# A change to a kernel

A Trainium2 kernel in raw Bass. Each change is traced through the code before it is run; then its result is given, and at the end why.

## The inputs

The reference program's inputs, by name, type and shape:

~~~text
L0_attn_x: float32 [8, 512, 128]
L0_attn_Wq: float32 [128, 128]
L0_attn_bq: float32 [128]
L0_attn_Wk: float32 [128, 128]
L0_attn_bk: float32 [128]
L0_attn_Wv: float32 [128, 128]
L0_attn_bv: float32 [128]
L0_attn_Wl: float32 [128, 128]
L0_attn_bl: float32 [128]
L0_attn_Wo: float32 [128, 128]
L0_attn_bo: float32 [128]
L0_ffn_w_router: float32 [128, 8]
L0_ffn_w1: float32 [8, 128, 512]
L0_ffn_b1: float32 [8, 512]
L0_ffn_w2: float32 [8, 512, 128]
L0_ffn_b2: float32 [8, 128]
L1_attn_W_in: float32 [128, 512]
L1_attn_W_conv: float32 [256, 1, 3]
L1_attn_W_xproj: float32 [256, 96]
L1_attn_W_dt: float32 [64, 256]
L1_attn_b_dt: float32 [256]
L1_attn_W_out: float32 [256, 128]
L1_attn_ln_g: float32 [256]
L1_attn_ln_b: float32 [256]
L1_ffn_router_w: float32 [128, 16]
L1_ffn_gate_w: float32 [16, 128, 64]
L1_ffn_up_w: float32 [16, 128, 64]
L1_ffn_down_w: float32 [16, 64, 128]
L1_ffn_shared_gate_w: float32 [128, 128]
L1_ffn_shared_up_w: float32 [128, 128]
L1_ffn_shared_down_w: float32 [128, 128]
~~~

## The kernel

This version passes the check below. Parts that the changes do not touch are left out, as marked.

~~~python
from contextlib import ExitStack
import concourse.bass as bass
from concourse import mybir
ALU = mybir.AluOpType
ACT = mybir.ActivationFunctionType
F32 = mybir.dt.float32
F32R = mybir.dt.float32r
BF16 = mybir.dt.bfloat16
AX_X = mybir.AxisListType.X
P = 128
B, T, E = 8, 512, 128
TILES = T // P
# ... lines 13 to 15 left out
PAIRS = NE1 // 2
# ... lines 17 to 28 left out
class Chain:
# ... lines 30 to 37 left out
    def end(self):
        assert self.k == self.per, (self.k, self.per)
def build(nc, a, out, phases=PHASES):
    nc.disable_value_cache = True
    with ExitStack() as ctx:
# ... lines 43 to 46 left out
        bank = [ctx.enter_context(nc.psum_tensor(f"bank{i}", [P, 512], F32)) for i in range(8)]
        x_res = sb("x_res", [P, B * TILES, E])
        xnT = [sb(f"xnT{i}", [P, T]) for i in range(2)]
        xn = sb("xn", [P, TILES, E])
        staged = [sb(f"staged{i}", [P, 2, HID]) for i in range(2)]
        wr0 = sb("wr0", [P, NE0])
        gate_up = sb("gate_up", [P, 2, PAIRS + 1, P])
        down_w = sb("down_w", [P, PAIRS, E])
        sh_d = sb("sh_d", [P, E])
# ... lines 56 to 69 left out
        w_out = sb("w_out", [P, DC, E])
# ... lines 71 to 92 left out
        def view(rows, cols, dt=F32, until=None):
            mem["count"] += 1
            return (until or mem[mem["now"]]).enter_context(nc.sbuf_tensor(f"shared{mem['count']}", [rows, cols], dt))[:, :]
# ... lines 96 to 120 left out
        def norm_a(v, f, b):
# ... lines 122 to 133 left out
            chain.end()
# ... lines 135 to 140 left out
        def norm_c(v, f, b):
# ... lines 142 to 144 left out
            for i in range(TILES):
                last = nc.vector.tensor_scalar(xn[:, i, :], x[:, i, :], mv[:, i, 0:1], rs_y[:, i:i + 1], ALU.subtract, ALU.mult)
# ... lines 147 to 153 left out
        def norm_act(f, par):
            nc.scalar.wait_ge(xnT_ps, f + 1)
            nc.scalar.copy(xnT[par][:], bank[7][:]).then_inc(xnT_ready, 1)
# ... lines 157 to 159 left out
        def sequences(eng, body, c0=0):
# ... lines 161 to 167 left out
        def load_weights(q):
            r1 = lambda v: v.rearrange("(o n) -> o n", o=1)
            weights = [
# ... lines 171 to 176 left out
                (down_w[:], a["L1_ffn_down_w"].rearrange("(j t) f o -> (t f) j o", t=2)),
# ... lines 178 to 188 left out
        def moe_phase(n, kind):
# ... lines 190 to 192 left out
            names = ("xh_ready", "xl_ready", "w_hi", "w_lo", "ct_ps", "ct_sb",
                     "row_loaded", "bc_ready", "up_ready", "act_done", "down_done", "back_ready")
            names += ("hh_ready", "h3_ready", "hl_ready", "y_used", "mixed")
            rt0 = B * sum(p in ("moe0", "moe1") for p in phases[:n]) - c0
            if kind not in moe_sems:
                moe_sems[kind] = {k: sem(f"moe{kind}_{k}") for k in names}
            s = {**moe_sems[kind], **route_sems}
            occ = phases[:n].count(phases[n])
            IT = PAIRS + 1
# ... lines 202 to 205 left out
            tmp = [view(P, T) for _ in range(2)]
            acc = [view(P, T) for _ in range(2)]
            xh, xl = ([view(P, T, F32R) for _ in range(2)] for _ in range(2))
            if kind == 0:
                RING = 2 * HC
                with ExitStack() as gone:
                    hid = [view(P, T, F32, gone) for _ in range(RING)]
                hl = [view(P, T, F32R) for _ in range(RING)]
                hh = [view(P, T, F32R) for _ in range(RING)]
                wh, wl_ = (view(P, NE0 * 2 * HID, F32R).rearrange("p (e k h) -> p e k h", e=NE0, k=2) for _ in range(2))
            else:
                hid = [view(P, T) for _ in range(5)]
                silu = [view(P, T) for _ in range(2)]
                gh, gl = (view(P, 2 * IT * P, F32R).rearrange("p (k j m) -> p k j m", k=2, j=IT) for _ in range(2))
# ... lines 220 to 240 left out
            def coef_act(b):
                nc.scalar.wait_ge(s["ct_ps"], b + 1)
                need(nc.scalar, s["row_loaded"], 16 * ROW_DMAS * b)
                nc.scalar.copy(coefT[0:ne, :], bank[6][0:ne, :]).then_inc(s["ct_sb"], 1)
            z, q, r, sel, th = (m[:, :, 0:ne] for m in (lg, rt_a, rt_b, rt_c, rt_th))
            def router_a(v, b):
# ... lines 247 to 252 left out
                nc.vector.tensor_tensor(z, ps, wide(rt_m), ALU.subtract).then_inc(s["z_ready"], 1)
# ... lines 254 to 266 left out
            def router_c(v, b, chain):
# ... lines 268 to 274 left out
                chain.end()
# ... lines 276 to 284 left out
            def pool1(b, par, first_, last_):
# ... lines 286 to 288 left out
                for e in range(PAIRS):
                    need(nc.gpsimd, s["hid_ready"], PAIRS * (b - 1) + e + 1)
                    nc.gpsimd.nop(nofuse=True)
                    nc.gpsimd.partition_broadcast(coefB[:, e, :], row[0:1, 8 + e, :]).then_inc(s["bc_half"], 1)
                    nc.gpsimd.wait_ge(s["bc_half"], PAIRS * b + e + 1)
                    nc.gpsimd.nop(nofuse=True)
                    nc.gpsimd.partition_broadcast(coefB[0:FE, e, :], row[0:1, e, :], channels=FE).then_inc(s["bc_ready"], 1)
            def back_pe(b, par):
# ... lines 297 to 299 left out
                else:
                    nc.tensor.wait_ge(s["acc_ready"], b + 1)
# ... lines 302 to 308 left out
            def hi_lo(out_bank, w_hi, w_lo, x_hi, x_lo, start, stop):
                nc.tensor.matmul(out_bank, w_hi, x_hi, start=start, stop=False)
                nc.tensor.matmul(out_bank, w_hi, x_lo, start=False, stop=False)
                return nc.tensor.matmul(out_bank, w_lo, x_hi, start=False, stop=stop)
            def xh_act(b, par):
                nc.scalar.wait_ge(xnT_ready, f0 + b + 1)
                nc.scalar.copy(xh[par][:], xnT[par][:]).then_inc(s["xh_ready"], 1)
            def xl_dve(v, b, par):
                v.wait_ge(s["xh_ready"], b + 1)
                nc.vector.tensor_tensor(xl[par][:], xnT[par][:], xh[par][:], ALU.subtract).then_inc(s["xl_ready"], 1)
            CH = NE0 * HC
            LAG = RING - 2 if kind == 0 else 0
            def load0(e):
                need(nc.sync, s["w_lo"], NE0 * occ + e - 1)
                nc.sync.dma_start(staged[e % 2][:, 0, :], a["L0_ffn_w1"][e]).then_inc(w_staged[e % 2], 16)
                nc.sync.dma_start(staged[e % 2][:, 1, :].rearrange("p (c o) -> p c o", o=E),
                                  a["L0_ffn_w2"][e].rearrange("(c p) o -> p c o", p=P)).then_inc(w_staged[e % 2], 16)
            def w_hi_act(e):
                nc.scalar.wait_ge(w_staged[e % 2], 32 * (occ * NE0 // 2 + e // 2 + 1))
                nc.scalar.copy(wh[:, e, :, :], staged[e % 2][:]).then_inc(s["w_hi"], 1)
            def w_lo_dve(v, e):
                v.wait_ge(s["w_hi"], NE0 * occ + e + 1)
                nc.vector.tensor_tensor(wl_[:, e, :, :], staged[e % 2][:], wh[:, e, :, :], ALU.subtract).then_inc(s["w_lo"], 1)
            def up0(b, par, k, first_):
# ... lines 333 to 335 left out
                if first_ and c == 0:
                    nc.tensor.wait_ge(s["w_lo"], NE0 * occ + e + 1)
                need(nc.tensor, s["act_done"], CH * b + k - 3)
                cols = slice(c * P, (c + 1) * P)
                hi_lo(bank[k % 4][:], wh[:, e, 0, cols], wl_[:, e, 0, cols], xh[par][:], xl[par][:], True, True).then_inc(s["up_ready"], 1)
            def down0(b, k):
                e, c = k // HC, k % HC
                nc.tensor.wait_ge(s["hl_ready"], CH * b + k + 1)
# ... lines 344 to 346 left out
                hi_lo(bank[4 + e % 2][:], wh[:, e, 1, cols], wl_[:, e, 1, cols], hh[k % RING][:], hl[k % RING][:], c == 0,
                      c == HC - 1).then_inc(s["down_done"], 1)
            def gelu0(b, k):
                e, c = k // HC, k % HC
                nc.scalar.wait_ge(s["up_ready"], CH * b + k + 1)
                need(nc.scalar, s["down_done"], CH * b + k + 1 - RING)
                nc.scalar.activation(hid[k % RING][:], bank[k % 4][:], ACT.Gelu_apprx_tanh,
                                     bias=vecs[:, V_B1 + k:V_B1 + k + 1]).then_inc(s["act_done"], 1)
            def hh_act(b, k):
                e, c = k // HC, k % HC
                nc.scalar.wait_ge(s["act_done"], CH * b + k + 1)
                nc.scalar.copy(hh[k % RING][:], hid[k % RING][:]).then_inc(s["hh_ready"], 1)
            def hl_dve(v, b, k):
                e, c = k // HC, k % HC
                if c < HC - 1:
                    v.wait_ge(s["hh_ready"], (HC - 1) * (NE0 * b + e) + c + 1)
                else:
                    v.wait_ge(s["act_done"], CH * b + k + 1)
                    nc.vector.tensor_copy(hh[k % RING][:], hid[k % RING][:]).then_inc(s["h3_ready"], 1)
                    v.wait_ge(s["h3_ready"], NE0 * b + e + 1)
                nc.vector.tensor_tensor(hl[k % RING][:], hid[k % RING][:], hh[k % RING][:], ALU.subtract).then_inc(s["hl_ready"], 1)
            def combine0(v, b, par, e):
                v.wait_ge(s["down_done"], CH * b + HC * (e + 1))
# ... lines 370 to 380 left out
            def pe0(b, par, first_, last_):
                for k in range(CH):
# ... lines 383 to 385 left out
                    elif not first_:
# ... lines 387 to 397 left out
            def act0(b, par, first_, last_):
                for k in range(CH):
# ... lines 400 to 402 left out
                    if k % HC:
                        hh_act(b, k - 1)
# ... lines 405 to 414 left out
            def dve0(v, b, par, first_, last_):
                for k in range(CH):
                    e, c = k // HC, k % HC
                    hl_dve(v, b, k)
# ... lines 419 to 462 left out
            SPLITS = ((0, 2), (2, IT))
            def g_hi_act():
                for k, (j0, j1) in enumerate(SPLITS):
                    nc.scalar.copy(gh[:, :, j0:j1, :], gate_up[:, :, j0:j1, :]).then_inc(s["w_hi"], 1)
            def g_lo_dve(v, k):
                j0, j1 = SPLITS[k]
                v.wait_ge(s["w_hi"], 2 * occ + k + 1)
                nc.vector.tensor_tensor(gl[:, :, j0:j1, :], gate_up[:, :, j0:j1, :], gh[:, :, j0:j1, :],
                                        ALU.subtract).then_inc(s["w_lo"], 1)
            def up1(b, par, j, first_):
# ... lines 473 to 475 left out
                if first_ and j in (0, 2):
                    nc.tensor.wait_ge(s["w_lo"], 2 * occ + j // 2 + 1)
                need(nc.tensor, s["gated"], IT * b + j - 1)
                hi_lo(bank[2 * q][:], gh[:, 0, j, :], gl[:, 0, j, :], xh[par][:], xl[par][:], True, True)
                hi_lo(bank[2 * q + 1][:], gh[:, 1, j, :], gl[:, 1, j, :], xh[par][:], xl[par][:], True, True).then_inc(s["up_ready"], 1)
            def down1(b, par, j):
                if j == 0:
                    nc.tensor.wait_ge(s["gated"], IT * b + 1)
                    need(nc.tensor, s["acc_ready"], b - 1 if c0 else prior(b))
                else:
                    nc.tensor.wait_ge(s["hid_ready"], PAIRS * b + j)
                w = sh_d[:] if j == 0 else down_w[:, j - 1, :]
                nc.tensor.matmul(bank[4 + par][:], w, hid[slot(j)][:], start=(j == 0), stop=(j == IT - 1)).then_inc(s["down_done"], 1)
            def slot(j):
                return 4 if j == 0 else (j - 1) % 4
            def silu1(b, par, j):
                q = (par + j) % 2
                nc.scalar.wait_ge(s["up_ready"], IT * b + j + 1)
                nc.scalar.activation(silu[q][:], bank[2 * q][:], ACT.Silu).then_inc(s["act_done"], 1)
            def gate1(v, b, par, j):
                q = (par + j) % 2
                v.wait_ge(s["act_done"], IT * b + j + 1)
                if j == 0:
                    need(v, s["down_done"], IT * (b - 1) + 1)
                    nc.vector.scalar_tensor_tensor(out=hid[slot(0)][:], in0=silu[q][:], scalar=0.5, in1=bank[2 * q + 1][:],
                                                   op0=ALU.mult, op1=ALU.mult).then_inc(s["gated"], 1)
                    return
                need(v, s["hid_ready"], PAIRS * b + (j - 2 if j > 2 else 1 - j))
                nc.vector.tensor_tensor(tmp[q][:], silu[q][:], bank[2 * q + 1][:], ALU.mult).then_inc(s["gated"], 1)
            def weigh1(v, b, par, j):
                q = (par + j) % 2
                v.wait_ge(s["gated"], IT * b + j + 1)
                v.wait_ge(s["bc_ready"], PAIRS * b + j)
                need(v, s["down_done"], IT * b + j - (3 if j > 4 else 4))
                nc.vector.tensor_tensor(hid[slot(j)][:], tmp[q][:], coefB[:, j - 1, :], ALU.mult).then_inc(s["hid_ready"], 1)
            def sum1(b, par):
                nc.scalar.wait_ge(s["down_done"], IT * (b + 1))
                nc.scalar.copy(acc[par][:], bank[4 + par][:]).then_inc(s["acc_ready"], 1)
            LAG1 = 3
            def pe1(b, par, first_, last_):
                for j in range(IT):
# ... lines 517 to 519 left out
                    elif not first_:
                        down1(b - 1, 1 - par, IT - LAG1 + j)
# ... lines 522 to 531 left out
            def act1(b, par, first_, last_):
                for j in range(IT):
# ... lines 534 to 546 left out
            def dve1(v, b, par, first_, last_):
                for j in range(IT):
# ... lines 549 to 555 left out
                    elif j == 0 and not first_:
                        weigh1(v, b - 1, 1 - par, IT - 1)
# ... lines 558 to 563 left out
                            norm_c(v, f0 + b + 1, (b + 1) % B)
                    if not last_:
                        if j == 3:
                            xl_dve(v, b + 1, 1 - par)
                        if j == 4:
                            router = router_a(v, b + 1)
                        if j == 5:
                            router_b(router)
                        if j == 6:
                            router_c(v, b + 1, router)
            def tensor(t):
                after_phases(t, n)
                if kind == 1:
                    t.wait_ge(w_loaded, 16 * N_WEIGHTS)
                router_pe(c0, 0)
                sequences(t, pe0 if kind == 0 else pe1, c0)
                if kind == 0:
                    for k in range(LAG):
                        down0(c0 + B - 1, CH - LAG + k)
                else:
                    for j in range(IT - LAG1, IT):
                        down1(c0 + B - 1, 1, j)
                back_pe(c0 + B - 1, 1)
            def scalar(c):
                after_phases(c, n)
                xh_act(c0, 0)
                if kind == 0:
                    w_hi_act(0)
                    w_hi_act(1)
                else:
                    c.wait_ge(w_loaded, 16 * N_WEIGHTS)
                    g_hi_act()
                router_act(c0)
                sequences(c, act0 if kind == 0 else act1, c0)
                if kind == 1:
                    sum1(c0 + B - 1, 1)
            def vector(v):
                after_phases(v, n)
                xl_dve(v, c0, 0)
                if kind == 0:
                    w_lo_dve(v, 0)
                    w_lo_dve(v, 1)
                else:
                    g_lo_dve(v, 0)
                    g_lo_dve(v, 1)
                opening["router"] = router_a(v, c0)
                sequences(v, lambda b, par, f, l: (dve0 if kind == 0 else dve1)(v, b, par, f, l), c0)
                if kind == 0:
                    for e in (NE0 - 2, NE0 - 1):
                        combine0(v, c0 + B - 1, 1, e)
                        mix_dve(v, c0 + B - 1, 1, e)
                else:
                    weigh1(v, c0 + B - 1, 1, IT - 1)
                back_dve(v, c0 + B - 1)
            def gpsimd(g):
                after_phases(g, n)
                sequences(g, pool0 if kind == 0 else pool1, c0)
            def sync(q):
                if kind == 0:
                    load0(0)
                    load0(1)
                    if n == 0:
                        load_x_rest(q)
                after_phases(q, n)
                sequences(q, sync0 if kind == 0 else row_sp, c0)
            return {"tensor": tensor, "scalar": scalar, "vector": vector, "gpsimd": gpsimd, "sync": sync}
        def moe1_phase(n):
            ne, IT, LAG1 = NE1, PAIRS + 1, 3
            occ = phases[:n].count(phases[n])
            c0 = B * occ
            f0 = B * n - c0
            rt0 = B * sum(p in ("moe0", "moe1") for p in phases[:n]) - c0
# ... lines 636 to 642 stand in the diff
            s = {**moe1_sems, **route_sems}
            new_phase()
            coefB = [view(P, PAIRS * T).rearrange("p (e t) -> p e t", e=PAIRS) for _ in range(2)]
            coefT = view(NE1, T)
            silu, tmp, acc = ([view(P, T) for _ in range(2)] for _ in range(3))
            hid = [view(P, T) for _ in range(4)]
# ... lines 649 to 654 stand in the diff
            wide = lambda m: m[:].unsqueeze(2).to_broadcast([P, TILES, ne])
            z, q, r, sel, th = (m[:, :, 0:ne] for m in (lg, rt_a, rt_b, rt_c, rt_th))
            def router_pe(b):
                nc.tensor.wait_ge(xnT_ready, f0 + b + 1)
                for i in range(TILES):
                    last = nc.tensor.matmul(bank[7][:, i * ne:(i + 1) * ne], xnT[b % 2][:, i * P:(i + 1) * P], wr1[:], start=True, stop=True)
                last.then_inc(s["lg_ready"], 1)
            def router_act(b):
                nc.scalar.wait_ge(s["z_ready"], rt0 + b + 1)
                nc.scalar.activation(th, z, ACT.Tanh, scale=0.5).then_inc(s["th_ready"], 1)
            def router_a(v, b):
                chain = Chain(v, rt_chain, RT_STEPS)
                chain.begin(rt0 + b)
                ps = bank[7][:, 0:TILES * ne].rearrange("p (i e) -> p i e", i=TILES)
                v.wait_ge(s["lg_ready"], rt0 + b + 1)
                need(v, s["coef_ready"], rt0 + b)
                chain(nc.vector.tensor_reduce(rt_m[:], ps, AX_X, ALU.max))
                nc.vector.tensor_tensor(z, ps, wide(rt_m), ALU.subtract).then_inc(s["z_ready"], 1)
                v.wait_ge(s["z_ready"], rt0 + b + 1)
                chain(nc.vector.scalar_tensor_tensor(out=q, in0=z, scalar=0.0, in1=first[:, :, 0:ne], op0=ALU.is_equal, op1=ALU.mult))
                chain(nc.vector.tensor_reduce(rt_n[:], q, AX_X, ALU.max))
                chain(nc.vector.tensor_tensor(sel, q, wide(rt_n), ALU.is_equal))
                return chain
            def router_b(chain):
                chain(nc.vector.scalar_tensor_tensor(out=r, in0=sel, scalar=-BIG, in1=z, op0=ALU.mult, op1=ALU.add))
                chain(nc.vector.tensor_reduce(rt_m[:], r, AX_X, ALU.max))
                chain(nc.vector.tensor_tensor(q, r, wide(rt_m), ALU.is_equal))
                chain(nc.vector.tensor_tensor(q, q, first[:, :, 0:ne], ALU.mult))
                chain(nc.vector.tensor_reduce(rt_n[:], q, AX_X, ALU.max))
                chain(nc.vector.tensor_tensor(q, q, wide(rt_n), ALU.is_equal))
                chain(nc.vector.tensor_tensor(sel, q, sel, ALU.add))
            def router_c(v, b, chain):
                v.wait_ge(s["th_ready"], rt0 + b + 1)
                chain(nc.vector.tensor_scalar(r, th, -1.0, 1.0, ALU.mult, ALU.add))
                chain(nc.vector.reciprocal(r, r))
                chain(nc.vector.scalar_tensor_tensor(out=r, in0=th, scalar=1.0, in1=r, op0=ALU.add, op1=ALU.mult))
                chain(nc.vector.tensor_reduce(rt_n[:], r, AX_X, ALU.add))
                chain(nc.vector.reciprocal(rt_m[:], rt_n[:]))
                chain(nc.vector.tensor_tensor(r, r, sel, ALU.mult))
                chain.end()
                need(v, s["ct_ps"], b)
                nc.vector.scalar_tensor_tensor(out=coef[:, :, 0:ne], in0=r, scalar=0.5, in1=wide(rt_m), op0=ALU.mult,
                                               op1=ALU.mult).then_inc(s["coef_ready"], 1)
            def coef_pe(b):
                nc.tensor.wait_ge(s["coef_ready"], rt0 + b + 1)
                need(nc.tensor, s["ct_sb"], b)
                if b - c0 > 2:
                    nc.tensor.wait_ge(x_upd, f0 + b - 2)
                for i in range(TILES):
                    last = nc.tensor.transpose(bank[6][0:ne, i * P:(i + 1) * P], coef[:, i, 0:ne], ident[:])
                last.then_inc(s["ct_ps"], 1)
            def coef_act(b):
                nc.scalar.wait_ge(s["ct_ps"], b + 1)
                need(nc.scalar, s["row_saved"], 16 * b)
                nc.scalar.copy(coefT[:], bank[6][0:ne, :]).then_inc(s["ct_sb"], 1)
            BC = 16 * HALVES
            def coef_sp(b):
                nc.sync.wait_ge(s["ct_sb"], b + 1)
                for g in range(GROUPS):
                    need(nc.sync, s[f"bc_ready{g}"], BC * b)
                nc.sync.dma_start(coef_rows, coefT[:]).then_inc(s["row_saved"], 16)
                nc.sync.wait_ge(s["row_saved"], 16 * (b + 1))
                need(nc.sync, s["weighed"], PAIRS * (b - 1))
                rows = coef_rows.rearrange("(j k) t -> k j t", k=HALVES)
                for g in range(GROUPS):
                    for k in range(HALVES):
                        js = slice(g * PG, (g + 1) * PG)
                        nc.sync.dma_start(coefB[b % 2][k * FE:(k + 1) * FE, js, :],
                                          rows[k][js].unsqueeze(0).to_broadcast([FE, PG, T])).then_inc(s[f"bc_ready{g}"], 16)
            def hi_lo(out_bank, w_hi, w_lo, x_hi, x_lo, start, stop):
                nc.tensor.matmul(out_bank, w_hi, x_hi, start=start, stop=False)
                nc.tensor.matmul(out_bank, w_hi, x_lo, start=False, stop=False)
                return nc.tensor.matmul(out_bank, w_lo, x_hi, start=False, stop=stop)
            def xh_act(b):
                nc.scalar.wait_ge(xnT_ready, f0 + b + 1)
                nc.scalar.copy(xh[b % 2][:], xnT[b % 2][:]).then_inc(s["xh_ready"], 1)
            def xl_dve(v, b):
                v.wait_ge(s["xh_ready"], b + 1)
                nc.vector.tensor_tensor(xl[b % 2][:], xnT[b % 2][:], xh[b % 2][:], ALU.subtract).then_inc(s["xl_ready"], 1)
            def shift_pool(f):
                nc.gpsimd.wait_ge(mv_ready, f + 1)
                nc.gpsimd.tensor_scalar(shift[:], mv[:, :, 0], -1.0, None, ALU.mult)
                norm_b(f)
                nc.gpsimd.wait_ge(rs_ready, f + 1)
                nc.gpsimd.tensor_tensor(shift[:], shift[:], rs_y[:], ALU.mult).then_inc(shift_ready, 1)
            def xn_act(f, b):
                nc.scalar.wait_ge(shift_ready, shift0 + f - f0 - c0 - 1)
                nc.scalar.wait_ge(xnT_ps, f)
                for i in range(TILES):
                    last = nc.scalar.activation(xn[:, i, :], x_of(b)[:, i, :], ACT.Identity, bias=shift[:, i:i + 1],
                                                scale=rs_y[:, i:i + 1])
                last.then_inc(xn_ready, 1)
            def g_hi_act(k):
                j0, j1 = SPLITS[k]
# ... lines 749 to 762 stand in the diff
                last.then_inc(s["up_ready"], 1)
            def silu1(b, j):
                t = IT * b + j
                nc.scalar.wait_ge(s["up_ready"], t + 1)
                nc.scalar.activation(silu[t % 2][:], bank[2 * (t % 2)][:], ACT.Silu).then_inc(s["silu_done"], 1)
            def gate1(v, b, j):
                t = IT * b + j
                v.wait_ge(s["silu_done"], t + 1)
                if j == 0:
                    need(v, s["down_done"], t - 3)
                    nc.vector.scalar_tensor_tensor(out=hid[t % 4][:], in0=silu[t % 2][:], scalar=0.5, in1=bank[2 * (t % 2) + 1][:],
                                                   op0=ALU.mult, op1=ALU.mult).then_inc(s["gated"], 1)
                    return
                need(v, s["weighed"], PAIRS * b + (j - 2 if j > 2 else 1 - j))
                nc.vector.tensor_tensor(tmp[t % 2][:], silu[t % 2][:], bank[2 * (t % 2) + 1][:], ALU.mult).then_inc(s["gated"], 1)
            def weigh1(eng, b, j):
                t = IT * b + j
                eng.wait_ge(s["gated"], t + 1)
                eng.wait_ge(s[f"bc_ready{(j - 1) // PG}"], BC * (b + 1))
                need(eng, s["down_done"], t - 3)
                nc.vector.tensor_tensor(hid[t % 4][:], tmp[t % 2][:], coefB[b % 2][:, j - 1, :], ALU.mult).then_inc(s["weighed"], 1)
            def down1(b, j):
                t = IT * b + j
                if j == 0:
                    nc.tensor.wait_ge(s["gated"], t + 1)
# ... lines 788 to 793 stand in the diff
                nc.scalar.wait_ge(s["down_done"], IT * (b + 1))
                nc.scalar.copy(acc[b % 2][:], bank[4 + b % 2][:]).then_inc(s["acc_ready"], 1)
            def back_pe(b, coefs):
                nc.tensor.wait_ge(s["acc_ready"], b + 1)
                nc.tensor.wait_ge(s["ct_sb"], coefs)
                for i in range(TILES):
                    last = nc.tensor.transpose(bank[6][:, i * P:(i + 1) * P], acc[b % 2][:, i * P:(i + 1) * P], ident[:])
                last.then_inc(s["back_ready"], 1)
            def back_dve(v, b):
                v.wait_ge(s["back_ready"], b + 1)
                nc.vector.tensor_tensor(flat(x_of(b - c0)), bank[6][:], flat(x_of(b - c0)), ALU.add).then_inc(x_upd, 1)
            end = c0 + B
            ahead = lambda b: b + 2 < end or (more and b + 2 == end)
            def tensor(t):
                after_phases(t, n)
                t.wait_ge(w_loaded, 16 * N_WEIGHTS)
                router_pe(c0)
                norm_pe(f0 + c0 + 1)
                for b in range(c0, end):
                    for j in range(IT):
                        up1(b, j)
                        if j >= LAG1:
                            down1(b, j - LAG1)
                        elif b > c0:
                            down1(b - 1, IT - LAG1 + j)
                        if b == c0 and j == 0:
                            coef_pe(b)
                        if j == 0 and b + 1 < end:
                            router_pe(b + 1)
                        if j == 6 and b + 1 < end:
                            coef_pe(b + 1)
                        if j == 7 and b > c0:
                            back_pe(b - 1, min(b + 2, end))
                        if j == 8 and ahead(b):
                            norm_pe(f0 + b + 2)
                for j in range(IT - LAG1, IT):
                    down1(end - 1, j)
                back_pe(end - 1, end)
            def scalar(c):
                after_phases(c, n)
                c.wait_ge(w_loaded, 16 * N_WEIGHTS)
                xh_act(c0)
                g_hi_act(0)
# ... lines 837 to 845 stand in the diff
                            router_act(b + 1)
                        if j == 2 and b + 1 < end:
                            xh_act(b + 1)
                        if j == 4 and b > c0:
                            sum1(b - 1)
                        if j == 6 and ahead(b):
                            xn_act(f0 + b + 2, (b + 2 - c0) % B)
                        if j == 7 and b + 1 < end:
                            coef_act(b + 1)
                        if j == 8 and ahead(b):
                            norm_act(f0 + b + 2, b % 2)
                sum1(end - 1)
            def vector(v):
                after_phases(v, n)
                xl_dve(v, c0)
                g_lo_dve(v, 0)
                chain = router_a(v, c0)
                router_b(chain)
                router_c(v, c0, chain)
# ... lines 865 to 870 stand in the diff
                        if j > 1:
# ... lines 872 to 877 stand in the diff
                            router_b(chain)
                        if j == 3 and b + 1 < end:
                            router_c(v, b + 1, chain)
                        if j == 4 and ahead(b):
                            norm_a(v, f0 + b + 2, (b + 2 - c0) % B)
                        if j == 6 and b + 1 < end:
                            xl_dve(v, b + 1)
                        if j == 8 and b > c0:
                            back_dve(v, b - 1)
                weigh1(v, end - 1, IT - 1)
                back_dve(v, end - 1)
            def gpsimd(g):
                after_phases(g, n)
                norm_b(f0 + c0 + 1)
                for b in range(c0, end):
                    for j in range(IT):
                        if j == 5 and ahead(b):
                            shift_pool(f0 + b + 2)
            def sync(q):
                after_phases(q, n)
                for b in range(c0, end):
                    coef_sp(b)
            return {"tensor": tensor, "scalar": scalar, "vector": vector, "gpsimd": gpsimd, "sync": sync}
        def attn_phase(n):
            f0 = B * n
            names = ("q_ps", "kk_ps", "vv_ps", "k_ps", "v_ps", "q_sb", "kk_sb", "vv_sb", "k_sb", "v_sb", "q_split", "k_split",
                     "q_chain", "k1", "k_rest", "k2", "zero_tile", "zeroed", "m_consts", "qk_ones", "v9_ready", "mx_ready", "mx_read", "m_chain",
                     "m_split", "mT_ps", "mT_sb", "st_ready", "exp_done", "av_done", "o_sb", "oT_ps", "o_tok", "o_chain",
                     "otT_ps", "ot_sb", "z_ready", "x_bo")
            s = {k: sem(f"p{n}_{k}") for k in names}
            saved = {c: sem(f"p{n}_{c}_saved") for c in "qk"}
            ld = [[sem(f"p{n}_qk_loaded{i}{g}") for g in range(H // HG)] for i in range(2)]
            m_ld = [[sem(f"p{n}_m_loaded{i}{g}") for g in range(H // HG)] for i in range(2)]
            new_phase()
            qa = [view(P, H * T, BF16).rearrange("p (h t) -> p h t", h=H) for _ in range(2)]
            ka = [view(P, H * T, BF16).rearrange("p (h t) -> p h t", h=H) for _ in range(2)]
            v_all = view(P, B * TILES * H * (HD + 1)).rearrange("p (n h d) -> p n h d", h=H, d=HD + 1)
            v9 = [view(P, TILES * H * (HD + 1)).rearrange("p (n h d) -> p n h d", h=H, d=HD + 1) for _ in range(2)]
            mneg = view(P, TILES * H).rearrange("p (i h) -> p i h", i=TILES)
            mrest = view(P, TILES * HG).rearrange("p (i h) -> p i h", i=TILES)
            mparts = view(P, TILES * 3 * HG, BF16).rearrange("p (i j h) -> p i j h", i=TILES, j=3)
            rec = view(P, TILES * HG).rearrange("p (i h) -> p i h", i=TILES)
            mT = [[view(3 * HG, T, BF16) for _ in range(H // HG)] for _ in range(2)]
            zero3, ones3 = view(3, T, BF16), view(3, T, BF16)
            zeros = view(P, T, BF16)
            new_part()
            q_sb, kk_sb, vv_sb, k_sb = (view(P, T) for _ in range(4))
            rest = {"q": view(P, T), "k": view(P, T)}
            parts = {c: [view(P, 3 * T, BF16).rearrange("p (j t) -> p j t", j=3) for _ in range(2)] for c in "qk"}
            new_part()
            probs = [view(P, HG * T).rearrange("p (h t) -> p h t", h=HG) for _ in range(2)]
            o_sb = view(P, T)
            o_tok = view(P, T).rearrange("p (i e) -> p i e", i=TILES)
            ot_sb = view(P, T)
            xbo = view(P, T)
            scratch = {c: nc.dram_tensor(f"p{n}_{c}_parts", (B, 3, P, T), BF16, kind="Internal").ap() for c in "qk"}
            scale = float(HD) ** -0.5
            STEPS = (H // HG) * TILES
            def pe_a(b, par, first_, last_):
                x = xnT[par][:]
                nc.tensor.wait_ge(xnT_ready, f0 + b + 1)
                for i, (w, ps, sb_) in enumerate(((wq_p[:], "q_ps", "q_sb"), (wk[:], "kk_ps", "kk_sb"), (wv[:], "vv_ps", "vv_sb"))):
                    need(nc.tensor, s[sb_], b)
                    nc.tensor.matmul(bank[i][:], w, x, start=True, stop=True).then_inc(s[ps], 1)
                nc.tensor.wait_ge(s["kk_sb"], b + 1)
                need(nc.tensor, s["k_sb"], b)
                nc.tensor.matmul(bank[3][:], wl_p[:], kk_sb[:], start=True, stop=True).then_inc(s["k_ps"], 1)
                nc.tensor.wait_ge(s["vv_sb"], b + 1)
                need(nc.tensor, s["v_sb"], b)
                for i in range(TILES):
                    last = nc.tensor.matmul(bank[4][:, i * P:(i + 1) * P], vv_sb[:, i * P:(i + 1) * P], wl[:], start=True, stop=True)
                last.then_inc(s["v_ps"], 1)
                if not last_:
                    norm_pe(f0 + b + 1)
            def act_a(b, par, first_, last_):
                nc.scalar.wait_ge(s["zero_tile"], 1)
                clear(nc.scalar, ka, b)
                def biased(i, ps, dst, at, done, free, count):
                    nc.scalar.wait_ge(s[ps], b + 1)
                    need(nc.scalar, s[free], count)
                    nc.scalar.activation(dst[:], bank[i][:], ACT.Identity, bias=vecs[:, at:at + 1]).then_inc(s[done], 1)
                biased(1, "kk_ps", kk_sb, V_BK, "kk_sb", "k_ps", b)
                biased(2, "vv_ps", vv_sb, V_BV, "vv_sb", "v_ps", b)
                biased(0, "q_ps", q_sb, V_BQ, "q_sb", "q_split", b)
                biased(3, "k_ps", k_sb, V_BL, "k_sb", "k_split", b)
# ... lines 963 to 966 left out
            def split_q(v, b, par):
# ... lines 968 to 973 left out
                chain(nc.vector.tensor_tensor(r[:], q_sb[:], p_[:, 0, :], ALU.subtract))
                chain(nc.vector.tensor_copy(p_[:, 1, :], r[:]))
                chain.end()
                nc.vector.tensor_tensor(p_[:, 2, :], r[:], p_[:, 1, :], ALU.subtract).then_inc(s["q_split"], 1)
            def k1_act(b, par):
                nc.scalar.wait_ge(s["k_sb"], b + 1)
                need(nc.scalar, saved["k"], 16 * b)
                nc.scalar.copy(parts["k"][par][:, 0, :], k_sb[:]).then_inc(s["k1"], 1)
            def k2_act(b, par):
                nc.scalar.wait_ge(s["k_rest"], b + 1)
                nc.scalar.copy(parts["k"][par][:, 1, :], rest["k"][:]).then_inc(s["k2"], 1)
            def split_k(b, par):
                nc.gpsimd.wait_ge(s["k1"], b + 1)
                need(nc.gpsimd, s["k_split"], b)
                nc.gpsimd.tensor_tensor(rest["k"][:], k_sb[:], parts["k"][par][:, 0, :], ALU.subtract).then_inc(s["k_rest"], 1)
                nc.gpsimd.wait_ge(s["k2"], b + 1)
                nc.gpsimd.tensor_tensor(parts["k"][par][:, 2, :], rest["k"][:], parts["k"][par][:, 1, :],
                                        ALU.subtract).then_inc(s["k_split"], 1)
            def clear(eng, tiles, b):
                copy = eng.copy if eng is nc.scalar else eng.tensor_copy
                for m in tiles:
                    copy(m[:, bass.ds(b * (H // B), H // B), :],
# ... lines 996 to 1049 left out
            RING = 3
# ... lines 1051 to 1063 left out
            def msplit_dve(v, b, g):
# ... lines 1065 to 1070 left out
                chain(nc.vector.tensor_tensor(mrest[:], m, mparts[:, :, 0, :], ALU.subtract))
                chain(nc.vector.tensor_copy(mparts[:, :, 1, :], mrest[:]))
                chain.end()
                nc.vector.tensor_tensor(mparts[:, :, 2, :], mrest[:], mparts[:, :, 1, :], ALU.subtract).then_inc(s["m_split"], 1)
# ... lines 1075 to 1080 left out
            def mT_act(b, par, g):
                nc.scalar.wait_ge(s["mT_ps"], b * GB + g + 1)
                nc.scalar.copy(mT[par][g][:], bank[7][:].bitcast(BF16)[0:3 * HG, 0:T]).then_inc(s["mT_sb"], 1)
# ... lines 1084 to 1086 left out
            def st_pe(b, par, st, hh):
                g, kt = st // TILES, st % TILES
                t = HG * st + hh
                if kt == 0 and hh == 0:
                    nc.tensor.wait_ge(m_ld[par][g], 16 * ((b // 2) + 1))
                need(nc.tensor, s["exp_done"], H * TILES * b + ring_free(t, RING))
                nc.tensor.matmul(bank[RING + t % RING][:], ka[par][:, g * HG + hh, kt * P:(kt + 1) * P], qa[par][:, g * HG + hh, :],
                                 start=True, stop=True).then_inc(s["st_ready"], 1)
            def exp_act(b, st, hh):
                t = HG * st + hh
                if hh == 0:
                    need(nc.scalar, s["av_done"], STEPS * b + st - 1)
                nc.scalar.wait_ge(s["st_ready"], H * TILES * b + t + 1)
                nc.scalar.activation(probs[st % 2][:, hh, :], bank[RING + t % RING][:], ACT.Exp, scale=scale).then_inc(s["exp_done"], 1)
            def av_pe(b, par, st):
# ... lines 1102 to 1107 left out
                for hh in range(HG):
                    last = nc.tensor.matmul(bank[6][32 * hh:32 * hh + HD + 1, :], v9[par][:, kt, g * HG + hh, :], probs[st % 2][:, hh, :],
                                            start=(kt == 0), stop=(kt == TILES - 1))
                last.then_inc(s["av_done"], 1)
            def o_act(b, g):
                nc.scalar.wait_ge(s["av_done"], STEPS * b + TILES * (g + 1))
                need(nc.scalar, s["oT_ps"], GB * b + g)
                nc.scalar.copy(o_sb[:], bank[6][:]).then_inc(s["o_sb"], 1)
# ... lines 1116 to 1136 left out
            def ot_act(b):
                nc.scalar.wait_ge(s["otT_ps"], b + 1)
                nc.scalar.copy(ot_sb[:], bank[7][:]).then_inc(s["ot_sb"], 1)
# ... lines 1140 to 1152 left out
            def pe_b(b, par, first_, last_):
                for st in range(STEPS):
                    g, kt = st // TILES, st % TILES
                    for what, hh in ORDER:
                        if what == "exp":
                            st_pe(b, par, st, hh)
                        elif what == "max" and not last_:
                            max_pe(b + 1, 1 - par, HG * st + hh)
                        elif what == "sum" and st:
                            av_pe(b, par, st - 1)
                        elif what == "sum" and not first_:
# ... lines 1164 to 1168 left out
                    elif kt == 0 and not last_:
# ... lines 1170 to 1178 left out
                    elif st > 1 and kt == 1:
# ... lines 1180 to 1189 left out
            def act_b(b, par, first_, last_):
                for st in range(STEPS):
                    g, kt = st // TILES, st % TILES
                    for hh in range(HG):
                        exp_act(b, st, hh)
                        if hh == 1 and kt == 0:
                            if st:
                                o_act(b, g - 1)
                            elif not first_:
                                o_act(b - 1, GB - 1)
                    if kt == 0:
                        if st == 0:
                            mT_act(b, par, GB - 1)
                        elif not last_:
# ... lines 1204 to 1206 left out
            def dve_b(v, b, par, first_, last_):
                for st in range(STEPS):
                    g, kt = st // TILES, st % TILES
                    if not last_:
                        for hh in range(HG):
                            max_dve(v, b + 1, HG * st + hh)
                    if kt == 3 and not last_:
                        msplit_dve(v, b + 1, g)
                    if kt == 1:
                        if st > 1:
                            o_dve(v, b, g - 1)
                        elif not first_:
# ... lines 1219 to 1317 left out
        def ssm_phase(n):
# ... lines 1319 to 1322 left out
            s = {k: sem(f"p{n}_{k}") for k in names}
# ... lines 1324 to 1332 left out
            xs_pad = [view(P, T + 2) for _ in range(DC)]
            conv = [view(P, T) for _ in range(DC)]
            xs = [[view(P, T) for _ in range(DC)] for _ in range(2)]
# ... lines 1336 to 1338 left out
            relu_t, e_t = ([view(P, DC * T).rearrange("p (c t) -> p c t", c=DC) for _ in range(2)] for _ in range(2))
            ln_t = view(P, DC * T).rearrange("p (c t) -> p c t", c=DC)
            dsum_t = [view(P, T) for _ in range(2)]
# ... lines 1342 to 1344 left out
            yg = [view(P, T) for _ in range(DC)]
            yz = [[view(P, T) for _ in range(DC)] for _ in range(2)]
# ... lines 1347 to 1373 left out
            def dtlo_act(b):
                nc.scalar.wait_ge(s["dtlo_ps"], b + 1)
                nc.scalar.copy(dtlo_all[:, bass.ds(b, 1), :], bank[4][0:DTR, :]).then_inc(s["dtlo_sb"], 1)
            def act_1(b, par, first_, last_):
                if not first_:
                    xs_act(b - 1, 1 - par)
                for c in range(DC):
                    nc.scalar.wait_ge(s["xs_ps"], 2 * DC * b + c + 1)
                    need(nc.scalar, s["conv"], DC * (b - 1) + c + 1)
                    nc.scalar.copy(xs_pad[c][:, 1:T + 1], bank[c][:]).then_inc(s["xs_sb"], 1)
# ... lines 1384 to 1399 left out
            def bs_dve(v, b, par):
# ... lines 1401 to 1407 left out
                chain.end()
                nc.vector.tensor_copy(c_all[:, bass.ds(b * TILES, TILES), :], bcx[:, :, DS:2 * DS]).then_inc(s["bs"], 1)
                v.wait_ge(s["bs"], b + 1)
            def dve_1(v, b, par, first_, last_):
# ... lines 1412 to 1420 left out
                chain.end()
# ... lines 1422 to 1448 left out
            def dm_act(b, par):
                nc.scalar.wait_ge(s["dm_ps"], b + 1)
                nc.scalar.copy(decays[0:1, bass.ds(b, 1), :], bank[4 + par][0:1, :]).then_inc(s["decay"], 1)
# ... lines 1452 to 1460 left out
            def dve_2(v, b, par, first_, last_):
# ... lines 1462 to 1472 left out
                chain.end()
                nc.vector.tensor_tensor(d[:], d[:], ln_t[:, 1, :], ALU.add).then_inc(s["dsum"], 1)
            def dve_4a(v, b):
# ... lines 1476 to 1487 left out
                chain.end()
            def yn_dve(v, b):
                v.wait_ge(s["y_rs"], b + 1)
                need(v, s["ynT_ps"], b)
                for i in range(TILES):
                    last = nc.vector.tensor_scalar(yn[:, i * P:(i + 1) * P].rearrange("p (r d) -> p r d", d=DS),
                                                   y[:, i, :].unsqueeze(1).to_broadcast([P, P // DS, DS]),
                                                   mv[:, i, 0:1], rs_y[:, i:i + 1], ALU.subtract, ALU.mult)
# ... lines 1496 to 1618 left out
        def _(q):
# ... lines 1620 to 1645 left out
        def _(g):
# ... lines 1647 to 1661 left out
        def _(c):
            c.wait_ge(vecs_ps, 1)
            nc.scalar.copy(vecs[:], bank[0][:, 0:NVEC]).then_inc(vecs_ready, 1)
# ... lines 1665 to 1668 left out
        def _(v):
# ... lines 1670 to 1677 left out
        def _(t):
# ... lines 1679 to 1690 left out
def kernel(**inputs):
# ... lines 1692 to 1701 left out
    out = nc.dram_tensor("out_x", (B, T, E), F32, kind="ExternalOutput").ap()
# ... lines 1703 to 1705 left out
~~~

## The check

Each version is built for the chip and then run in the instruction-level simulator with its race detector on. The run must end, and the outputs must be finite and agree with the reference within bounds. A version can fail by a data race, a semaphore race, a deadlock, NaN or inf, wrong values, a read of memory that it has not written, or a refusal by the build. The simulator fills memory that was never written with NaN and refuses most reads of bytes that still belong to an earlier tile.

## Change 1, to the kernel above

~~~diff
--- before.py
+++ after.py
@@ -636,7 +636,7 @@
             shift0 = (B - 1) * occ
             more = n + 1 < len(phases)
             names = ("xh_ready", "xl_ready", "g_hi", "g_lo", "ct_ps", "ct_sb",
-                     "row_saved", "bc_ready0", "bc_ready1", "up_ready", "silu_done", "gated", "weighed", "down_done", "acc_ready",
+                     "row_saved", "bc_ready0", "bc_ready1", "up_ready", "silu_done", "gated", "weighed", "hh_ready", "hl_ready", "down_done", "acc_ready",
                      "back_ready")
             if not moe1_sems:
                 moe1_sems.update({k: sem(f"moe1_{k}") for k in names})
@@ -649,6 +649,9 @@
             xh, xl = ([view(P, T, F32R) for _ in range(2)] for _ in range(2))
             gh, gl = (view(P, 2 * IT * P, F32R).rearrange("p (k j m) -> p k j m", k=2, j=IT) for _ in range(2))
             coef_rows = nc.dram_tensor(f"p{n}_coef_rows", (ne, T), F32, kind="Internal").ap()
+            SPLIT_DOWN = (1, 3, 5, 7)
+            hh, hl = ([view(P, T, F32R) for _ in range(2)] for _ in range(2))
+            dh, dl = (view(P, len(SPLIT_DOWN) * E, F32R).rearrange("p (j e) -> p j e", e=E) for _ in range(2))
             RT_STEPS, HALVES, GROUPS = 17, 2, 2
             PG = PAIRS // GROUPS
             SPLITS = ((0, 2), (2, IT))
@@ -749,14 +752,32 @@
                 nc.scalar.copy(gh[:, :, j0:j1, :], gate_up[:, :, j0:j1, :]).then_inc(s["g_hi"], 1)
             def g_lo_dve(v, k):
                 j0, j1 = SPLITS[k]
-                v.wait_ge(s["g_hi"], 2 * occ + k + 1)
+                v.wait_ge(s["g_hi"], 3 * occ + k + 1)
                 nc.vector.tensor_tensor(gl[:, :, j0:j1, :], gate_up[:, :, j0:j1, :], gh[:, :, j0:j1, :], ALU.subtract).then_inc(s["g_lo"], 1)
+            def d_hi_act():
+                nc.scalar.copy(dh[:], down_w[:, 0:PAIRS:2, :]).then_inc(s["g_hi"], 1)
+            def d_lo_dve(v):
+                v.wait_ge(s["g_hi"], 3 * occ + 3)
+                nc.vector.tensor_tensor(dl[:], down_w[:, 0:PAIRS:2, :], dh[:], ALU.subtract).then_inc(s["g_lo"], 1)
+            def nth(b, j):
+                return len(SPLIT_DOWN) * b + SPLIT_DOWN.index(j)
+            def hh_act(b, j):
+                nc.scalar.wait_ge(s["weighed"], PAIRS * b + j)
+                k = nth(b, j)
+                if k > 1:
+                    pb, pj = (k - 2) // len(SPLIT_DOWN), SPLIT_DOWN[(k - 2) % len(SPLIT_DOWN)]
+                    nc.scalar.wait_ge(s["down_done"], IT * pb + pj + 1)
+                nc.scalar.copy(hh[k % 2][:], hid[(IT * b + j) % 4][:]).then_inc(s["hh_ready"], 1)
+            def hl_dve(v, b, j):
+                k = nth(b, j)
+                v.wait_ge(s["hh_ready"], k + 1)
+                nc.vector.tensor_tensor(hl[k % 2][:], hid[(IT * b + j) % 4][:], hh[k % 2][:], ALU.subtract).then_inc(s["hl_ready"], 1)
             def up1(b, j):
                 t = IT * b + j
                 if j == 0:
                     nc.tensor.wait_ge(s["xl_ready"], b + 1)
                 if b == c0 and j in (0, 2):
-                    nc.tensor.wait_ge(s["g_lo"], 2 * occ + j // 2 + 1)
+                    nc.tensor.wait_ge(s["g_lo"], 3 * occ + j // 2 + 1)
                 need(nc.tensor, s["gated"], t - 1)
                 for k in range(2):
                     last = hi_lo(bank[2 * (t % 2) + k][:], gh[:, k, j, :], gl[:, k, j, :], xh[b % 2][:], xl[b % 2][:], True, True)
@@ -788,6 +809,13 @@
                     need(nc.tensor, s["acc_ready"], b - 1)
                 else:
                     nc.tensor.wait_ge(s["weighed"], PAIRS * b + j)
+                if j in SPLIT_DOWN:
+                    k, i = nth(b, j), SPLIT_DOWN.index(j)
+                    nc.tensor.wait_ge(s["hl_ready"], k + 1)
+                    if b == c0 and i == 0:
+                        nc.tensor.wait_ge(s["g_lo"], 3 * occ + 3)
+                    hi_lo(bank[4 + b % 2][:], dh[:, i, :], dl[:, i, :], hh[k % 2][:], hl[k % 2][:], False, False).then_inc(s["down_done"], 1)
+                    return
                 w = sh_d[:] if j == 0 else down_w[:, j - 1, :]
                 nc.tensor.matmul(bank[4 + b % 2][:], w, hid[t % 4][:], start=(j == 0), stop=(j == IT - 1)).then_inc(s["down_done"], 1)
             def sum1(b):
@@ -837,9 +865,14 @@
                 router_act(c0)
                 g_hi_act(1)
                 norm_act(f0 + c0 + 1, (c0 + 1) % 2)
+                d_hi_act()
                 for b in range(c0, end):
                     for j in range(IT):
                         silu1(b, j)
+                        if j - 2 in SPLIT_DOWN:
+                            hh_act(b, j - 2)
+                        elif b > c0 and j + IT - 2 in SPLIT_DOWN:
+                            hh_act(b - 1, j + IT - 2)
                         if b == c0 and j == 0:
                             coef_act(b)
                         if j == 1 and b + 1 < end:
@@ -865,6 +898,7 @@
                 norm_a(v, f0 + c0 + 1, 1)
                 g_lo_dve(v, 1)
                 norm_c(v, f0 + c0 + 1, 1)
+                d_lo_dve(v)
                 for b in range(c0, end):
                     for j in range(IT):
                         gate1(v, b, j)
@@ -872,6 +906,10 @@
                             weigh1(v, b, j - 1)
                         elif j == 0 and b > c0:
                             weigh1(v, b - 1, IT - 1)
+                        if j - 2 in SPLIT_DOWN:
+                            hl_dve(v, b, j - 2)
+                        elif b > c0 and j + IT - 2 in SPLIT_DOWN:
+                            hl_dve(v, b - 1, j + IT - 2)
                         if j == 1 and b + 1 < end:
                             chain = router_a(v, b + 1)
                         if j == 2 and b + 1 < end:
~~~

### Trace

1. Hunks in order.
 - Names: adds `hh_ready` and `hl_ready` to the moe1 semaphores.
 - Views: `SPLIT_DOWN = (1, 3, 5, 7)`; F32R `hh`, `hl` (two of [128, 512] each); `dh`, `dl` ([128, 4, 128] each).
 - `g_lo_dve`, `up1`: the `g_hi` and `g_lo` bases go from `2 * occ` to `3 * occ`.
 - New `d_hi_act`, `d_lo_dve`, `nth`, `hh_act`, `hl_dve`.
 - `down1`: for split j, three F32R matmuls into bank `4 + b % 2` after a wait on `hl_ready`, then return.
 - `scalar`: `d_hi_act()` before the loop; `hh_act` two steps behind `silu1`, with an `elif` for the previous b.
 - `vector`: `d_lo_dve(v)` before the loop; `hl_dve` with the same two conditions.

2. Constants. The line defining NE1 is left out. `dh` has 4 entries and is copied from `down_w[:, 0:PAIRS:2, :]`, so PAIRS is 7 or 8. `PG = PAIRS // GROUPS` with `PAIRS = NE1 // 2` and events at j == 8 in the loops point to PAIRS = 8, IT = 9. The stride-2 slice takes 0, 2, 4, 6, which are j - 1 for j = 1, 3, 5, 7, so `dh[:, i, :]` is the right weight.

3. Space. Added per partition: `hh` and `hl` 4 × 2 KiB, `dh` and `dl` 2 × 2 KiB, 12 KiB together. The phase's printed views come to about 80 KiB before it. Resident tensors are partly left out, so the total cannot be formed; no printed line shows an overflow.

4. Do the new `g_hi` and `g_lo` counts hold? In occ 0 ScalarE increments `g_hi` in `g_hi_act(0)`, `g_hi_act(1)`, `d_hi_act`: 1, 2, 3. `g_lo_dve` waits for 1 and 2, `d_lo_dve` for 3. VectorE raises `g_lo` to 1, 2, 3; `up1` waits for 1 at j = 0 and 2 at j = 2, `down1` for 3 at its first split j. With occ = 1 every base moves by 3, matching three increments each. Consistent.

5. Can the preamble stall? `d_hi_act` stands after `norm_act(f0 + c0 + 1, ...)`, which needs `xnT_ps`, hence `norm_c` on VectorE. `norm_c` precedes `d_lo_dve(v)`, so VectorE does not wait for `d_hi_act` before giving ScalarE what it needs. `down_w` is read after `c.wait_ge(w_loaded, 16 * N_WEIGHTS)` on ScalarE, and VectorE reads it after `g_hi`. No cycle here.

6. Are the new operands legal? `hh` and `dh` are written by `nc.scalar.copy` into F32R views, as `xh` and `gh` are, and `hl` and `dl` by a subtract like `xl` and `gl`. All lie in SBUF. The matmul operands are [128, 128] stationary and [128, 512] moving, with one bank as output. `hi_lo(..., False, False)` adds to the group opened at j == 0 by `start=(j == 0)` and ended at j = 8, which is not split. The Trainium skill's PSUM page states that a matmul without the first flag adds where the written bit is set; the j = 0 matmul set it over all 512 columns.

7. Can `hid` be overwritten while the new readers use it? Slot t % 4 is rewritten at t + 4 by `weigh1` or `gate1` after `need(..., s["down_done"], t - 3)`, which is the completion of the down at the old t. That down waited for `hl_ready` k + 1, and `hl_dve` waited for `hh_ready` k + 1. Both reads therefore end before the overwrite.

8. Can `hh` or `hl` be overwritten early? For k > 1 `hh_act` waits for `down_done` of product k - 2. Example b = 1, j = 1: k = 4, k - 2 = 2, so pb = 0, pj = 5, wait value 6. `hl_dve` for k follows `hh_ready` k + 1, hence also that wait. Two slots suffice.

9. First trip, b = 0. ScalarE: j = 3 runs `hh_act(0, 1)`, j = 5 `hh_act(0, 3)`, j = 7 `hh_act(0, 5)`. The first needs `weighed` 1, from `weigh1(0, 1)` at VectorE step 2, whose `bc_ready0` follows `coef_act(0)` on ScalarE at j = 0. VectorE runs `hl_dve` at the same j. TensorE takes `down1(0, 1)` at j = 4 and `down1(0, 5)` at j = 8, each after its halves are due. `hh_act(0, 5)` at step 7 needs `down_done` of (0, 1), from TensorE step 4. Progress is possible. `hl_ready` reaches 3.

10. Where does j = 7 of b = 0 come? `j - 2` is at most 6, so the first condition never gives 7. The `elif b > c0 and j + IT - 2 in SPLIT_DOWN` gives j + 7 = 7 at j = 0 of b = 1: `hh_act(0, 7)` and `hl_dve(v, 0, 7)`. TensorE's `down1(0, 7)` falls at j = 1 of b = 1 (IT - LAG1 + j = 7) and waits for `hl_ready` 4, which is then reached. Middle trips such as b = 4 go the same way.

11. Who does j = 7 of the last b? With c0 = 0, end = 8, it would need j = 0 of b = 8, outside `range(c0, end)`. The tails printed after the loops are `sum1(end - 1)` on ScalarE, and `weigh1(v, end - 1, IT - 1)` and `back_dve(v, end - 1)` on VectorE. Neither has `hh_act(end - 1, 7)` or `hl_dve(v, end - 1, 7)`, and no hunk touches those tails.

12. TensorE's tail is `for j in range(IT - LAG1, IT): down1(end - 1, j)`, that is j = 6, 7, 8. At j = 7, `nth(7, 7)` = 4·7 + 3 = 31, so the wait is `hl_ready` >= 32. Increments in the phase: three per b for 8 trips (24) plus seven carried j = 7 ones, 31. The wait cannot be met.

13. What do the other engines do then? ScalarE's `sum1(7)` waits for `down_done` 72, but TensorE stopped after `down1(7, 6)`, at 70. VectorE's final `weigh1(7, 8)` passes (t = 71, needs 68), then `back_dve(7)` waits for `back_ready` 8, which TensorE never sends. No engine reaches a later phase's `hl_dve` that could supply the missing count. With PAIRS = 7 the same j = 7 would also fall outside the loop, so the finding does not rest on the left-out constant.

14. Weighing: the semaphore bases, slot reuse, PSUM accumulation and preamble all close. The missing last pair of j = 7 copies in the tail is certain on every schedule, in the first moe1 phase. The forecast is a deadlock with TensorE on `hl_ready`, ScalarE on `down_done` and VectorE on `back_ready`; the only rival is an unseen space total.

Verdict before the run: it deadlocks (chance of passing: 2 in 100).

### Result

The version deadlocked.

~~~text
DeadlockException: Deadlock detected!
simulate(): machine quiescent with 17 timeline(s) still parked — deadlock:
  Core 0: PE waits for DVE, DVE waits for PE.
  The program has branches, so an instruction said to be still to come may never run.
  Core 0: PE is stuck at I-32208 (Matmult, kernel.py:728): moe1_hl_ready (Sem213) is 31 and must be >= 32. DVE I-20945 (TensorTensor, kernel.py:774) would add 1, but comes 403 instructions after I-19642, where DVE is stuck; 30 more instructions would add to it.
  Core 0: DVE is stuck at I-19642 (TensorTensor, kernel.py:832): moe1_back_ready (Sem216) is 7 and must be >= 8. PE I-32218 (Matmult, kernel.py:828) would add 1, but comes 8 instructions after I-32208, where PE is stuck; 8 more instructions would add to it.
  Core 0: ACT is stuck at I-9205 (TensorCopy, kernel.py:823): moe1_down_done (Sem214) is 70 and must be >= 
~~~

## Trying a fix

Steps 11 and 12 found it: `moe1_hl_ready` at 31 of 32 is the missing j = 7 pair. ACT's `moe1_down_done` 70 and DVE's `moe1_back_ready` 7 of 8 follow as step 13 states. Both tails must issue that pair before their closing waits.

~~~diff
--- before.py
+++ after.py
@@ -888,4 +888,5 @@
                         if j == 8 and ahead(b):
                             norm_act(f0 + b + 2, b % 2)
+                hh_act(end - 1, IT - 2)
                 sum1(end - 1)
             def vector(v):
@@ -924,4 +925,5 @@
                             back_dve(v, b - 1)
                 weigh1(v, end - 1, IT - 1)
+                hl_dve(v, end - 1, IT - 2)
                 back_dve(v, end - 1)
             def gpsimd(g):
~~~

`hh_act(7, 7)` needs `weighed` 63 and `down_done` 67, both within reach; `hl_dve` then brings `hl_ready` to 32, so TensorE can finish. VectorE's preceding `weigh1` needs only `down_done` 68. Counts become 32 per phase, matching `nth` at the next phase's start, and no space is added. The remaining risk is a later phase or the numerical bounds, which the deadlock kept from being tested. Chance of passing: 90 in 100.

The patched version passed the check.

The run confirms that TensorE gets its 32nd `hl_ready` and that the outputs hold their bounds; it was not run on a chip. The patch cures the fault and gives up no part of the change. By the code, both calls could also stand in the loop, guarded by the last b and j = 8, if `hh_act` comes after `silu1` and `hl_dve` after `weigh1` (not run). "needs only `down_done` 68" is too narrow: that `weigh1` also waits for `gated` 72 and a `bc_ready1` count.

## Why change 1 failed

A wait for at least a count ends only if the increments already made and those that can still be reached come to that count. Before the change `down1` read `hid` directly after `weighed`, and the old tails already held `weigh1(v, end - 1, IT - 1)` and `sum1(end - 1)` for the work that they owed. A chip would hang too: the Trainium skill's page on debugging hangs names unsatisfiable semaphore waits as a cause (not run).

The trace in hindsight. Steps 11 and 12 decided it, and step 13 also foresaw where the other two engines park. The failing run's counts confirm the first moe1 phase and PAIRS = 8, which step 2 inferred with the line defining NE1 left out. The space total left open in step 3 is settled, since the version was built and simulated, and so is step 9's progress through the first trips. The accuracy of the split products, which the deadlock left open, is settled within the check's bounds by the pass of the patched version.

To carry over. When work is delayed by some steps of a loop and carried into the next outer trip, list the items the last trip still owes and find each in the tail of every engine involved, then compare total increments with the last wait.
